# A change to a kernel

A Trainium2 kernel in Tile. Each change is traced through the code before it is run; then its result is given, and at the end why.

## The inputs

From the reference program:

~~~python
kernel_name = 'mk_cond_seq_d4_seqx_r4_1508e6'
~~~

The reference program's inputs, by name, type and shape:

~~~text
x: float32 [32, 256, 256]
cond_2048: float32 [32, 512]
cond_1024: float32 [32, 256]
mask_BxS_ik0: int32 [32, 256]
mask_BxS_ff1: float32 [32, 256]
mask_BxSx1_fk1: float32 [32, 256, 1]
L0_cond_norm_scale: float32 [256]
L0_cond_norm_bias: float32 [256]
L0_cond_Wq: float32 [256, 256]
L0_cond_bq: float32 [256]
L0_cond_Wk: float32 [256, 256]
L0_cond_bk: float32 [256]
L0_cond_Wv: float32 [256, 256]
L0_cond_bv: float32 [256]
L0_cond_film_emb_W: float32 [512, 512]
L0_cond_film_emb_b: float32 [512]
L0_cond_film_norm_scale: float32 [256]
L0_cond_film_norm_bias: float32 [256]
L0_cond_film_out_W: float32 [256, 256]
L0_cond_film_out_b: float32 [256]
L1_cond_norm_w: float32 [256]
L1_cond_norm_b: float32 [256]
L1_cond_q_w: float32 [256, 256]
L1_cond_q_b: float32 [256]
L1_cond_k_w: float32 [256, 256]
L1_cond_k_b: float32 [256]
L1_cond_v_w: float32 [256, 256]
L1_cond_v_b: float32 [256]
L1_cond_emb_w: float32 [512, 512]
L1_cond_emb_b: float32 [512]
L1_cond_sb_norm_w: float32 [256]
L1_cond_sb_norm_b: float32 [256]
L1_cond_out_w: float32 [256, 256]
L1_cond_out_b: float32 [256]
L2_cond_norm1_g: float32 [256]
L2_cond_norm1_b: float32 [256]
L2_cond_norm2_g: float32 [256]
L2_cond_norm2_b: float32 [256]
L2_cond_Wx: float32 [512, 256]
L2_cond_bx: float32 [512]
L2_cond_Wz: float32 [512, 256]
L2_cond_bz: float32 [512]
L2_cond_Wf: float32 [256, 512]
L2_cond_bf: float32 [256]
L2_cond_Wada: float32 [768, 512]
L2_cond_bada: float32 [768]
L2_cond_Wc1: float32 [512, 512]
L2_cond_bc1: float32 [512]
L2_cond_Wc2: float32 [512, 512]
L2_cond_bc2: float32 [512]
L2_cond_Wdbc1: float32 [96, 512]
L2_cond_Wdt1: float32 [512, 64]
L2_cond_bdt1: float32 [512]
L2_cond_Alog1: float32 [512, 16]
L2_cond_Dp1: float32 [512]
L2_cond_Wdbc2: float32 [96, 512]
L2_cond_Wdt2: float32 [512, 64]
L2_cond_bdt2: float32 [512]
L2_cond_Alog2: float32 [512, 16]
L2_cond_Dp2: float32 [512]
L3_cond_ln_w: float32 [256]
L3_cond_ln_b: float32 [256]
L3_cond_Wq: float32 [256, 256]
L3_cond_bq: float32 [256]
L3_cond_Wk: float32 [256, 256]
L3_cond_bk: float32 [256]
L3_cond_Wv: float32 [256, 256]
L3_cond_bv: float32 [256]
L3_cond_W_emb: float32 [512, 512]
L3_cond_b_emb: float32 [512]
L3_cond_ln2_w: float32 [256]
L3_cond_ln2_b: float32 [256]
L3_cond_W_out: float32 [256, 256]
L3_cond_b_out: float32 [256]
~~~

## The kernel

This version passes the check below. Parts that the changes do not touch are left out, as marked.

~~~python
from contextlib import ExitStack
import concourse.bass as bass
import concourse.tile as tile
from concourse import mybir
from concourse.masks import make_identity
from concourse._compat import with_exitstack
F32 = mybir.dt.float32
I32 = mybir.dt.int32
AF = mybir.ActivationFunctionType
ALU = mybir.AluOpType
AX = mybir.AxisListType
# ... lines 12 to 19 stand in the diff
    ("ng2", 2), ("nb2", 2), ("bx", 4), ("bz", 4), ("bc1", 4), ("bc2", 4),
    ("bdt1", 4), ("bdt2", 4), ("dp1", 4), ("dp2", 4),
    ("ng3", 2), ("nb3", 2), ("fg3", 2), ("fb3", 2), ("fe3", 4),
]
_COL = {}
for _n, _w in _COLS:
# ... lines 26 to 43 stand in the diff
    nc.gpsimd.memset(nhalf, -0.5)
    def load(name, shape, src, eng=None, pool=None, **kw):
# ... lines 46 to 56 stand in the diff
    for i, name in enumerate(("bo0", "bo1", "bf", "bo3")):
        r, j = divmod(_ROWS.index(name), 3)
        nc.scalar.dma_start(out=brow[32 * i : 32 * i + 1], in_=a["rows"][r : r + 1, j])
    def bias_row(i):
        at = slice(32 * i, 32 * i + 1)
        return brow[at], ones[at]
    def wtile(name, k, m):
        return const.tile([P, k, m], F32, name="w_" + name)
    def wsrc(name):
        return a[name].rearrange("(k p) m -> p k m", p=P)
    wo = [const.tile([P, 2, 256], F32, name=f"wo{i}") for i in range(3)]
    wfo = wtile("wf", 4, 256)
    blocks = load("blocks", [P, 2, P], a["blocks"])
    w0 = {n: wtile(n + "0", 2, 256) for n in ("wk", "wv", "wq")}
    w3 = {n: wtile(n + "3", 2, 256) for n in ("wk", "wv", "wq")}
    w1 = {"wq": wtile("wq1", 2, 512), "wk": wtile("wk1", 2, 512), "wv": wtile("wv1", 2, 256)}
    wx = wtile("wx", 2, 512)
    wcz = [wtile(f"wcz{d}", 2, 512) for d in range(2)]
    wdm = [wtile(f"wdm{d}", 2, R + 1 + N) for d in range(2)]
    wbt = [wtile(f"wbt{d}", 2, N) for d in range(2)]
    wdp = wtile("wdp", 2, 512)
    wdt = const.tile([R + 1, 2, 512], F32, name="wdt")
    aneg = [const.tile([P, 4, N], F32, name=f"alog{i}") for i in (1, 2)]
    mm = const.tile([2 * B, 3, D], F32, name="mm")
    mod, mb = mm[B : 2 * B], mm[0:B]
# ... lines 82 to 89 stand in the diff
        wraw = {}
        for n in ("wk0", "wv0", "wq0"):
            wraw[n] = load("r" + n, [P, 2, 256], wsrc(n), pool=pre)
        for n, m in (("wq1", 512), ("wk1", 512), ("wv1", 256)):
            wraw[n] = load("r" + n, [P, 2, m], wsrc(n), nc.scalar, pre)
        def col(name, i=None):
            o, w = _COL[name]
            return cols[:, o : o + w] if i is None else cols[:, o + i : o + i + 1]
        cond = load("cond", [B, 512], a["cond"], pool=pre)
        m0i = load("m0i", [B, S], a["mask0"], nc.scalar, pre, dtype=I32)
        m1 = load("m1", [B, S], a["mask1"], nc.scalar, pre)
        m3 = load("m3", [B, S], a["mask3"], nc.scalar, pre)
        wf = {}
        for l in (0, 1, 3):
            wf[l] = load(f"fw{l}", [P, 4, 512], a[f"film{l}"].rearrange("(k p) m -> p k m", p=P), pool=pre, tag="fw", bufs=1)
        for i, n in enumerate(("wo0", "wo1", "wo3")):
            nc.scalar.dma_start(out=wo[i], in_=wsrc(n))
        wraw["wz"] = load("rwz", [P, 2, 512], wsrc("wz"), nc.scalar, pre)
        wc = [load(f"rwc{i}", [P, 4, 512], wsrc(f"wc{i}"), nc.scalar, pre, tag="rwc", bufs=1) for i in (1, 2)]
        wdbc = [load(f"rwdbc{i}", [P, 4, 96], wsrc(f"wdbc{i}"), nc.scalar, pre) for i in (1, 2)]
        for i in (1, 2):
            nc.scalar.dma_start(out=wdt[0:R, i - 1, :], in_=a[f"wdt{i}"])
            nc.scalar.dma_start(out=aneg[i - 1], in_=a[f"alog{i}"].rearrange("(c p) n -> p c n", p=P))
        wraw["wx"] = load("rwx", [P, 2, 512], wsrc("wx"), nc.scalar, pre)
        for n in ("wk3", "wv3", "wq3"):
            wraw[n] = load("r" + n, [P, 2, 256], wsrc(n), nc.scalar, pre)
        nc.scalar.dma_start(out=wfo, in_=wsrc("wf"))
        wada = load("wada", [P, 4, 768], a["wada"].rearrange("(k p) m -> p k m", p=P), nc.sync, pre)
        bada = load("bada", [1, 768], a["bada"], nc.sync, pre)
        g1 = load("g1", [B, D], a["n1g"].to_broadcast([B, D]), nc.sync, pre)
        b1 = load("b1", [B, D], a["n1b"].to_broadcast([B, D]), nc.sync, pre)
        at1 = pre.tile([1, 256], F32, name="at1")
        nc.gpsimd.memset(at1, 0.0)
        nc.gpsimd.memset(at1[:, 255:256], 1.0)
        last = pre.tile([P, P], F32, name="last")
        nc.gpsimd.memset(last, 0.0)
        nc.gpsimd.memset(last[:, P - 1 : P], 1.0)
        at64 = pre.tile([P, R + 1], F32, name="at64")
        nc.gpsimd.memset(at64, 0.0)
        nc.gpsimd.memset(at64[:, R : R + 1], 1.0)
        def fold_of(l):
            f = pre.tile([P, 2, 256], F32, tag="fold", name=f"fold{l}", bufs=2)
            v = pre.tile([P, 1], F32, tag="foldv", name="foldv", bufs=2)
            nc.gpsimd.memset(f, 0.0)
            for k in range(2):
                nc.vector.tensor_scalar(f[:, k, k * P : (k + 1) * P], ident, col(f"ng{l}", k), None, ALU.mult)
            nc.vector.scalar_tensor_tensor(v, ident[:, P - 1 : P], -1.0, col(f"ng{l}", 1), ALU.mult, ALU.mult)
            nc.vector.tensor_scalar(f[:, 1, 0:255], f[:, 1, 0:255], v, None, ALU.add)
# ... lines 138 to 140 left out
        def diag_cols(name):
            t = pre.tile([P, 4, P], F32, tag="dcol", name="dcol", bufs=2)
            nc.vector.tensor_tensor(
                t, ident.unsqueeze(1).to_broadcast([P, 4, P]), col(name).unsqueeze(2).to_broadcast([P, 4, P]), ALU.mult
            )
            return t
        def fold(f, w, m, dst, brow_=None, bcol=None):
            for c in range(2):
                ps = bank()[:, :m]
# ... lines 150 to 154 left out
                if biased and bcol is None:
# ... lines 156 to 161 left out
                nc.any.tensor_copy(dst[:, c, :], ps)
        f = fold_of(0)
        for n in ("wk", "wv", "wq"):
# ... lines 165 to 170 left out
        ps = bank()
# ... lines 172 to 175 left out
        for l in (0, 1, 3):
            ps = bank()
            pv = ps[:, :128].rearrange("p (c b) -> p c b", b=B)
# ... lines 179 to 204 left out
        ps = bank()
        for i in range(3):
            for c in range(2):
                o = (2 * i + c) * B
                nc.tensor.transpose(ps[:, o : o + B], mv_[:, i, c * P : (c + 1) * P], ident[:B, :B])
        nc.vector.tensor_copy(valid.rearrange("p i c b -> p (i c b)"), ps[:, : 6 * B])
        f = fold_of(1)
        fold(f, wraw["wq1"], 512, w1["wq"], bcol="qb1")
        fold(f, wraw["wk1"], 512, w1["wk"], bcol="kb1")
        fold(f, wraw["wv1"], 256, w1["wv"], brow_="bv1")
        ada = pre.tile([B, 768], F32, name="ada")
        for lo, n in ((0, 512), (512, 256)):
            ps = bank()
            for k in range(4):
                nc.tensor.matmul(ps[:B, :n], scT[:, k, :], wada[:, k, lo : lo + n], start=k == 0, stop=False)
            nc.tensor.matmul(ps[:B, :n], ones[0:1, :B], bada[0:1, lo : lo + n], start=False, stop=True)
            nc.vector.tensor_copy(ada[:, lo : lo + n], ps[:B, :n])
        nc.vector.tensor_scalar(ada[:, 256:512], ada[:, 256:512], 1.0, None, ALU.add)
        nc.vector.tensor_tensor(mod[:, 0, :], ada[:, 256:512], g1, ALU.mult)
        nc.vector.tensor_tensor(mod[:, 1, :], ada[:, 256:512], b1, ALU.mult)
        nc.vector.tensor_tensor(mod[:, 1, :], mod[:, 1, :], ada[:, 0:256], ALU.add)
        nc.vector.tensor_copy(mod[:, 2, :], ada[:, 512:768])
        f = fold_of(2)
        wzt = pre.tile([P, 4, 256], F32, name="wzt")
        for e in range(4):
            ps = bank()[:, :256]
# ... lines 231 to 234 left out
            nc.any.tensor_copy(wzt[:, e, :], ps)
        bz = wzt[:, :, 255:256].rearrange("p e o -> p (e o)")
        nc.vector.tensor_tensor(bz, bz, col("bz"), ALU.add)
        dpt = pre.tile([P, 4, 256], F32, name="dpt")
        for d in range(2):
            wct = pre.tile([P, 4, 256], F32, tag="wct", name="wct")
            for e in range(4):
                ps = bank()[:, :256]
# ... lines 243 to 246 left out
                nc.any.tensor_copy(wct[:, e, :], ps)
            bcz = wct[:, :, 255:256].rearrange("p e o -> p (e o)")
            nc.vector.tensor_tensor(bcz, bcz, col(f"bc{d + 1}"), ALU.add)
            for e in range(4):
                if d == 0:
                    nc.vector.tensor_scalar(dpt[:, e, :], wct[:, e, :], col("dp1", e), None, ALU.mult)
                else:
                    nc.vector.scalar_tensor_tensor(
                        dpt[:, e, :], wct[:, e, :], col("dp2", e), dpt[:, e, :], ALU.mult, ALU.add
                    )
            for src_, dst in ((wct, wcz[d]),) if d == 0 else ((wct, wcz[d]), (dpt, wdp)):
                for c in range(2):
                    ps = bank()
                    for e in range(4):
                        nc.tensor.transpose(ps[:, e * P : (e + 1) * P], src_[:, e, c * P : (c + 1) * P], ident)
                    nc.any.tensor_copy(dst[:, c, :], ps)
            for c in range(2):
                ps = bank()[:, :96]
# ... lines 265 to 268 left out
                nc.vector.tensor_copy(wdm[d][:, c, 0:R], ps[:, 0:R])
                nc.vector.tensor_copy(wbt[d][:, c, :], ps[:, R : R + N])
                nc.vector.tensor_copy(wdm[d][:, c, R + 1 :], ps[:, R + N :])
            nc.vector.memset(wdm[d][:, 0, R : R + 1], 0.0)
            nc.vector.tensor_copy(wdm[d][:, 1, R : R + 1], ident[:, P - 1 : P])
            ps = bank()
            nc.tensor.matmul(
                ps[: R + 1], at64, diag_cols(f"bdt{d + 1}").rearrange("p c q -> p (c q)"), start=True, stop=True
            )
            nc.vector.tensor_copy(wdt[R : R + 1, d, :], ps[R : R + 1])
        fold(f, wraw["wx"], 512, wx, bcol="bx")
        nc.vector.tensor_scalar(wfo, wfo, 0.5, None, ALU.mult)
        for t in aneg:
            nc.scalar.activation(t, t, AF.Exp)
            nc.vector.tensor_scalar(t, t, -1.0, None, ALU.mult)
        f = fold_of(3)
# ... lines 285 to 323 stand in the diff
        ps = bank()
# ... lines 325 to 340 stand in the diff
        yield
        return xT
    def tok_proj(xT, w, bias=None, nk=2):
        ps = bank()
# ... lines 345 to 355 stand in the diff
        yn = work(ch, 0)
        normed(yn, y, nm, rs)
        yield
        ps = turn(yn)
# ... lines 360 to 375 stand in the diff
        dh = D // heads
        hc = heads // 2
        kp = bank()
# ... lines 379 to 420 stand in the diff
        qT = copy_of(turn(qe), work(ch, 4))
        yield
        ap = bank()
        lhs, rhs = (kS, vS) if k_first else (vS, kS)
# ... lines 425 to 460 stand in the diff
        yield
# ... lines 462 to 469 stand in the diff
                for j in range(2):
# ... lines 471 to 513 stand in the diff
        for g2 in range(2):
            av = None
            for h8 in range(8):
                h = 8 * g2 + h8
                g, j = divmod(h, 4)
# ... lines 519 to 534 stand in the diff
                yield
            yT = copy_of(av, work(ch, 2))
            yield
# ... lines 538 to 546 stand in the diff
            yield
# ... lines 548 to 659 stand in the diff
        diags[b, d, k] = t
    def scan(b, d):
# ... lines 662 to 738 stand in the diff
        yield from act_of(b)
        if b + 1 < B:
            yield from front(b + 1)
    for _ in front(0):
        pass
    for b in range(B):
        chains = [(back(b - 1), 1)] if b > 0 else []
        chains.append((ahead(b), 2))
        for d in range(2):
            if d == 1:
                while 1 not in state[b] or "act" not in state[b]:
                    next(chains[-1][0])
            for _ in scan(b, d):
                for chain, units in chains:
                    for _ in range(units):
                        next(chain, None)
        for chain, _ in chains:
            for _ in chain:
# ... lines 757 to 762 stand in the diff
    z = {k: np.asarray(v) for k, v in i.items()}
    def heads(w):
        w = w.reshape(-1, 16, 16)
        return np.concatenate([w, np.zeros(w.shape, f)], -1)
    def head_cols(v, one):
        v = heads(v)
        v[:, :, one] = 1.0
        return v.reshape(512)
# ... lines 771 to 787 left out
    at = np.arange(128)
    pat = np.zeros((B, 128), f)
    pat[:, 16::32] = 1.0
    o = {
        "x": z["x"], "cond": z["cond_2048"],
        "mask0": z["mask_BxS_ik0"], "mask1": z["mask_BxS_ff1"], "mask3": z["mask_BxSx1_fk1"].reshape(B, S),
        "cols": np.concatenate([c[n].reshape(w, 128) for n, w in _COLS]).T,
# ... lines 795 to 801 left out
        "wz": z["L2_cond_Wz"].T, "wx": z["L2_cond_Wx"].T, "wf": z["L2_cond_Wf"].T,
# ... lines 803 to 807 left out
        "blocks": np.stack([(at[:, None] // n == at[None] // n).astype(f) for n in (16, 32)], 1),
        "pat": pat,
    }
    return {k: np.ascontiguousarray(v) for k, v in o.items()}
def kernel(**inputs):
# ... lines 813 to 815 left out
    arrays, args = {}, {}
    for name, v in _arrays(inputs).items():
        arrays[f"in_{name}_dram"] = v
        args[name] = nc.dram_tensor(
            f"in_{name}_dram", v.shape, mybir.dt.from_np(v.dtype), kind="ExternalInput"
        ).ap()
    out = nc.dram_tensor("out_0_dram", (B, S, D), F32, kind="ExternalOutput").ap()
    with tile.TileContext(nc) as tc:
        cond_seq_kernel(tc, args, out)
    r = _run(nc, [arrays], core_ids=[0])
    return r.results[0]["out_0_dram"]
~~~

## The check

Each version is built for the chip and then run in the instruction-level simulator with its race detector on. The run must end, and the outputs must be finite and agree with the reference within bounds. A version can fail by a data race, a semaphore race, a deadlock, NaN or inf, wrong values, a read of memory that it has not written, or a refusal by the build. The simulator fills memory that was never written with NaN and refuses most reads of bytes that still belong to an earlier tile. Tile gives a tile its slot at its first write; tiles of one tag take their slots in the order in which the code first writes them, while other ready work may be reordered; a deadlock over slots is found when the kernel is built.

## Change 1, to the kernel above

~~~diff
--- before.py
+++ after.py
@@ -12,8 +12,6 @@
 P = 128
 B, S, D, E, N, R = 32, 256, 256, 512, 16, 64
 EPS = 1e-5
-DIAGS = 9
-HBUFS = 4
 _COLS = [
     ("ng0", 2), ("nb0", 2), ("fg0", 2), ("fb0", 2), ("fe0", 4),
     ("ng1", 2), ("nb1", 2), ("fg1", 2), ("fb1", 2), ("fe1", 4), ("qb1", 4), ("kb1", 4),
@@ -26,18 +24,215 @@
     _COL[_n] = (sum(w for _, w in _COL.values()), _w)
 NCOL = sum(w for _, w in _COLS)
 _ROWS = ["bk0", "bk3", "bq0", "bv0", "bo0", "bv1", "bo1", "bf", "bq3", "bv3", "bo3"]
+_BUFFERS = [
+    ("x", 1, [P, 2, D]), ("x1", 1, [P, 2, D]), ("x2", 2, [P, 2, D]), ("xs", 1, [P, 2, D]), ("gate", 2, [P, D]),
+    ("xT2", 2, [P, 2, S]), ("u", 1, [P, 4, S]), ("dl", 2, [P, 4, S]), ("duT", 4, [P, 2, S]),
+    ("dbc", 1, [R + 1 + N, S]), ("dg", 9, [P, 2, 2, P]), ("cc", 3, [P, 2, S]), ("dA", 2, [P, 1025]),
+    ("h", 4, [P, 2, 2, S]), ("y", 1, [P, 4, S]), ("act", 1, [P, 4, S]),
+    ("qa", 1, [P, 4, S]), ("ka", 1, [P, 4, S]), ("va", 1, [P, 2, 16, 32]), ("ex", 2, [P, 2, S]), ("mT", 1, [16, S]),
+    ("xnf", 1, [P, 2, D]), ("xnb", 1, [P, 2, D]), ("wf", 5, [P, 2, D]), ("wb", 5, [P, 2, D]), ("at", 2, [P, 2, P]),
+    ("x3", 1, [P, 2, D]), ("xo", 1, [P, 2, D]),
+    ("st", 3, [P, 2, 6]), ("mv", 3, [P, 2, 2]), ("rs", 3, [P, 2]), ("nm", 3, [P, 2]), ("km", 3, [P, 2]),
+    ("ks", 3, [P, 2]), ("qm", 2, [P, 32]), ("rq", 2, [P, 32]), ("mx", 2, [P, 2, 16]),
+    ("rd", 2, [P, 2, 8]), ("bt", 2, [P, N // 2, 2, 2]),
+]
+_BANKS = [("dbu", 2, [P, 2, 2, S]), ("yp", 1, [P, 2, S]), ("g", 3, [P, 512])]
+_AHEAD = 700
+class View:
+    def __init__(self, tile_, ap):
+        self.tile, self.ap = tile_, ap
+    @property
+    def shape(self):
+        return self.ap.shape
+    def __getitem__(self, key):
+        return View(self.tile, self.ap[key])
+    def __getattr__(self, name):
+        f = getattr(self.ap, name)
+        return lambda *args, **kw: View(self.tile, f(*args, **kw))
+class Op:
+    __slots__ = ("engine", "name", "args", "kw", "takes", "frees", "after", "left", "next", "cost", "late", "locks", "end")
+class Tile:
+    __slots__ = ("name", "uses", "place", "ops", "pitch")
+def _extent(ap, pitch):
+    (step, n), rest = ap.ap[0], ap.ap[1:]
+    if step == 0 or ap.space != bass.MemoryType.SB:
+        return 0, P, 0, 1 << 30
+    p0, lo = divmod(ap.offset, pitch)
+    hi = lo
+    for st, c in rest:
+        if st < 0:
+            lo += st * (c - 1)
+        else:
+            hi += st * (c - 1)
+    return p0, p0 + (n - 1) * (step // pitch) + 1, lo, hi + 1
+class Engine:
+    def __init__(self, plan, name):
+        self._plan, self._name = plan, name
+    def __getattr__(self, method):
+        return lambda *args, **kw: self._plan.add(self._name, method, args, kw)
+class Plan:
+    def __init__(self, nc):
+        self.nc = nc
+        self.buffers, self.ops = {}, []
+        for name in ("tensor", "vector", "scalar", "gpsimd", "sync"):
+            setattr(self, name, Engine(self, name))
+    def place(self, name, tiles):
+        self.buffers[name] = tiles
+    def tile(self, name):
+        t = Tile()
+        t.name, t.uses, t.place, t.ops = name, [], None, 0
+        ap = self.buffers[name][0][:]
+        t.pitch = ap.ap[0][0]
+        return View(t, ap)
+    def add(self, engine, method, args, kw):
+        op = Op()
+        op.engine, op.name, op.args, op.kw = engine, method, args, kw
+        op.takes, op.frees, op.next, op.left, op.end = [], [], [], 0, None
+        views = [(v, i == 0) for i, v in enumerate(args)] + [(v, k in ("out", "accum_out")) for k, v in kw.items()]
+        before = {}
+        for v, writes in views:
+            if not isinstance(v, View):
+                continue
+            t, e = v.tile, _extent(v.ap, v.tile.pitch)
+            for o, w, x in t.uses:
+                if (w or writes) and o is not op and e[0] < x[1] and x[0] < e[1] and e[2] < x[3] and x[2] < e[3]:
+                    before[id(o)] = o
+            t.uses.append((op, writes, e))
+        for o in before.values():
+            o.next.append(op)
+            op.left += 1
+        op.cost, op.late = _cost(engine, method, views)
+        op.locks = _locks(engine, method, views)
+        self.ops.append(op)
+        return op
+    def emit(self):
+        place(self)
+def _space(v):
+    return "P" if v.tile.name in ("g", "dbu", "yp") else "S" if v.tile.name != "cd" else "D"
+def _elements(v):
+    n = 1
+    for c in v.shape[1:]:
+        n *= c
+    return n
+def _cost(engine, method, views):
+    tiles = [(v, w) for v, w in views if isinstance(v, View)]
+    n = max([_elements(v) for v, w in tiles if w] or [0])
+    if engine == "sync":
+        return 0.06, 2.6
+    if engine == "tensor":
+        if method == "transpose":
+            return 0.11, 0.25
+        return max(0.065, n / 1170), 0.25
+    if engine == "scalar":
+        ptr = sum(1 for v, _ in views if not isinstance(v, (View, float, int)) and getattr(v, "shape", (0, 0))[1:] == (1,))
+        return 0.2 + n / 1400 + 0.05 * ptr, 0.1
+    n = max(_elements(v) for v, _ in tiles)
+    if engine == "gpsimd":
+        if method == "tensor_tensor":
+            return (0.7 if n < 8 else 0.12 + n * 0.00223), 0.1
+        return 0.2 + n / 1000, 0.1
+    if method == "tensor_tensor_scan":
+        return 0.15 + n / 480, 0.08
+    return 0.1 + n / 940, 0.08
+def _locks(engine, method, views):
+    if engine != "vector":
+        return False
+    tiles = [(v, w) for v, w in views if isinstance(v, View)]
+    if any(_space(v) == "P" for v, _ in tiles):
+        return False
+    return method not in ("bn_stats", "bn_aggr", "tensor_reduce", "reciprocal")
+def place(plan):
+    ops, nc = plan.ops, plan.nc
+    for i, op in enumerate(ops):
+        op.after = 0.0
+        seen = set()
+        for v in list(op.args) + list(op.kw.values()):
+            if isinstance(v, View) and id(v.tile) not in seen:
+                seen.add(id(v.tile))
+                v.tile.ops += 1
+                op.takes.append(v.tile)
+    rank = {id(op): i for i, op in enumerate(ops)}
+    free = {name: [(0.0, i) for i in range(len(ts))] for name, ts in plan.buffers.items()}
+    queue = {name: [] for name in plan.buffers}
+    for op in ops:
+        for t in op.takes:
+            if not t.uses:
+                continue
+            t.uses = None
+            queue[t.name].append(t)
+    for ts in queue.values():
+        ts.reverse()
+    until = dict.fromkeys(("tensor", "vector", "scalar", "gpsimd", "sync"), 0.0)
+    ready = [op for op in ops if not op.left]
+    done = 0
+    order = []
+    first = 0
+    while done < len(ops):
+        while ops[first].end is not None:
+            first += 1
+        best = None
+        for op in ready:
+            r = rank[id(op)]
+            if r > first + _AHEAD:
+                continue
+            at = max(op.after, until[op.engine])
+            if op.locks:
+                at = max(at, until["gpsimd"])
+            held = False
+            for t in op.takes:
+                if t.place is None:
+                    n = len(free[t.name])
+                    if not n or (n == 1 and queue[t.name][-1] is not t):
+                        held = True
+                        break
+                    at = max(at, min(free[t.name])[0])
+            if held:
+                continue
+            key = (at if at > until[op.engine] + 0.02 else until[op.engine], r)
+            if best is None or key < best[0]:
+                best = (key, at, op)
+        (_, at, op) = best
+        ready.remove(op)
+        for t in op.takes:
+            if t.place is None:
+                f = min(free[t.name])
+                free[t.name].remove(f)
+                t.place = f[1]
+                ts = queue[t.name]
+                if ts[-1] is t:
+                    while ts and ts[-1].place is not None:
+                        ts.pop()
+        op.end = at + op.cost
+        until[op.engine] = op.end
+        if op.locks:
+            until["gpsimd"] = max(until["gpsimd"], op.end)
+        for t in op.takes:
+            t.ops -= 1
+            if not t.ops:
+                free[t.name].append((op.end + op.late, t.place))
+        for o in op.next:
+            o.after = max(o.after, op.end if o.engine == op.engine and op.engine != "sync" else op.end + op.late)
+            o.left -= 1
+            if not o.left:
+                ready.append(o)
+        order.append(op)
+        done += 1
+    def real(v):
+        if not isinstance(v, View):
+            return v
+        t = plan.buffers[v.tile.name][v.tile.place][:]
+        return bass.AP(t.tensor, v.ap.offset, v.ap.ap)
+    for op in order:
+        getattr(getattr(nc, op.engine), op.name)(
+            *[real(v) for v in op.args], **{k: real(v) for k, v in op.kw.items()}
+        )
+    return order
 @with_exitstack
 def cond_seq_kernel(ctx: ExitStack, tc: tile.TileContext, a: dict, out: bass.AP):
     nc = tc.nc
     PSUM = bass.MemoryType.PSUM
     const = ctx.enter_context(tc.tile_pool(name="const", bufs=1))
-    small = ctx.enter_context(tc.tile_pool(name="small", bufs=3))
-    psU = ctx.enter_context(tc.tile_pool(name="psU", bufs=2, space=PSUM))
-    psY = ctx.enter_context(tc.tile_pool(name="psY", bufs=1, space=PSUM))
-    psG = ctx.enter_context(tc.tile_pool(name="psG", bufs=3, space=PSUM))
     dram = ctx.enter_context(tc.tile_pool(name="dram", bufs=1, space=bass.MemoryType.DRAM))
-    def bank():
-        return psG.tile([P, 512], F32, tag="g", name="g")
     ident = const.tile([P, P], F32, name="ident")
     make_identity(nc, ident)
     nhalf = const.tile([P, 2], F32, name="nhalf")
@@ -46,11 +241,6 @@
         t = (pool or const).tile(shape, kw.pop("dtype", F32), name=name, **kw)
         (eng or nc.sync).dma_start(out=t, in_=src)
         return t
-    x_tiles = {}
-    def load_x(b):
-        t = const.tile([P, 2, D], F32, name="x") if not x_tiles else x_tiles["tile"]
-        nc.sync.dma_start(out=t, in_=a["x"][b].rearrange("(c p) d -> p c d", p=P))
-        x_tiles["tile"] = t
     ones = const.tile([P, P], F32, name="ones")
     nc.gpsimd.memset(ones, 1.0)
     brow = const.tile([P, 256], F32, name="brow")
@@ -82,8 +272,9 @@
     valid = const.tile([P, 3, 2, B], F32, name="valid")
     film = {}
     mrow = dram.tile([B, S], F32, name="mrow")
-    with tc.tile_pool(name="pre", bufs=1) as pre:
-        load_x(0)
+    with tc.tile_pool(name="pre", bufs=1) as pre, tc.tile_pool(name="psS", bufs=4, space=PSUM) as psS:
+        def bank():
+            return psS.tile([P, 512], F32, tag="g", name="g")
         cols = load("cols", [P, NCOL], a["cols"], pool=pre)
         rows = pre.tile([1, 11, 256], F32, name="rows")
         nc.scalar.dma_start(out=rows, in_=a["rows"].rearrange("i j d -> (i j) d")[0:11].unsqueeze(0))
@@ -285,39 +476,43 @@
         for n in ("wk", "wv", "wq"):
             fold(f, wraw[n + "3"], 256, w3[n], brow_="b" + n[1] + "3")
     wk = ctx.enter_context(tc.tile_pool(name="wk", bufs=1))
-    big = ctx.enter_context(tc.tile_pool(name="big", bufs=2))
-    dA_tiles = []
-    for i in range(2):
-        t = big.tile([P, 1025], F32, name=f"dA{i}", bufs=1)
+    ps = ctx.enter_context(tc.tile_pool(name="ps", bufs=1, space=PSUM))
+    q = Plan(nc)
+    for name, n, shape in _BUFFERS:
+        q.place(name, [wk.tile(shape, F32, name=f"{name}{i}") for i in range(n)])
+    for name, n, shape in _BANKS:
+        q.place(name, [ps.tile(shape, F32, name=f"{name}{i}") for i in range(n)])
+    q.place("cd", [dram.tile([N, S], F32, name=f"cd{i}") for i in range(3)])
+    for t in q.buffers["dA"]:
         nc.gpsimd.memset(t[:, 0:1025:256], 0.0)
-        dA_tiles.append(t)
-    va = wk.tile([P, 2, 16, 32], F32, name="va")
-    nc.gpsimd.memset(va, 0.0)
-    nc.gpsimd.memset(va[:, :, :, 16:17], 1.0)
-    xn_tiles = {}
+    for t in q.buffers["va"]:
+        nc.gpsimd.memset(t, 0.0)
+        nc.gpsimd.memset(t[:, :, :, 16:17], 1.0)
     for ch in ("f", "b"):
-        xn_tiles[ch] = wk.tile([P, 2, 256], F32, name=f"xn{ch}")
-        nc.gpsimd.memset(xn_tiles[ch][:, :, 255:256], 1.0)
+        for t in q.buffers["xn" + ch]:
+            nc.gpsimd.memset(t[:, :, 255:256], 1.0)
+    def bank():
+        return q.tile("g")
     def work(ch, slot, cols=D):
-        return wk.tile([P, 2, cols], F32, tag=f"{ch}{slot}", name=f"{ch}{slot}")
+        return q.tile("w" + ch if cols == D else "at")
     def stats(src, negate=True):
-        st = small.tile([P, 2, 6], F32, tag="st", name="st")
-        mv = small.tile([P, 2, 2], F32, tag="mv", name="mv")
-        rs = small.tile([P, 2], F32, tag="rs", name="rs")
+        st = q.tile("st")
+        mv = q.tile("mv")
+        rs = q.tile("rs")
         for c in range(2):
-            nc.vector.bn_stats(st[:, c, :], src[:, c, :])
+            q.vector.bn_stats(st[:, c, :], src[:, c, :])
         for c in range(2):
-            nc.vector.bn_aggr(mv[:, c, :], st[:, c, :])
-        nc.gpsimd.tensor_scalar(rs, mv[:, :, 1], EPS, None, ALU.add)
-        nc.gpsimd.tensor_tensor(rs, rs, nhalf, ALU.pow)
+            q.vector.bn_aggr(mv[:, c, :], st[:, c, :])
+        q.gpsimd.tensor_scalar(rs, mv[:, :, 1], EPS, None, ALU.add)
+        q.gpsimd.tensor_tensor(rs, rs, nhalf, ALU.pow)
         if not negate:
             return mv, rs
-        nm = small.tile([P, 2], F32, tag="nm", name="nm")
-        nc.gpsimd.tensor_scalar(nm, mv[:, :, 0], -1.0, None, ALU.mult)
+        nm = q.tile("nm")
+        q.gpsimd.tensor_scalar(nm, mv[:, :, 0], -1.0, None, ALU.mult)
         return nm, rs
     def normed(dst, src, nm, rs, n=D):
         for c in range(2):
-            nc.gpsimd.tensor_scalar(
+            q.gpsimd.tensor_scalar(
                 dst[:, c, 0:n], src[:, c, 0:n], nm[:, c : c + 1], rs[:, c : c + 1], ALU.add, ALU.mult
             )
     def turn(src):
@@ -325,16 +520,16 @@
         for i in range(2):
             for j in range(2):
                 o = i * 256 + j * P
-                nc.tensor.transpose(ps[:, o : o + P], src[:, j, i * P : (i + 1) * P], ident)
+                q.tensor.transpose(ps[:, o : o + P], src[:, j, i * P : (i + 1) * P], ident)
         return ps
     def flat(t):
         return t.rearrange("p a b -> p (a b)")
     def copy_of(ps, t):
-        nc.scalar.copy(flat(t), ps)
+        q.scalar.copy(flat(t), ps)
         return t
     def norm_T(ch, src, dst=None):
         nm, rs = stats(src)
-        xn = xn_tiles[ch]
+        xn = q.tile("xn" + ch)
         normed(xn, src, nm, rs, D - 1)
         yield
         xT = copy_of(turn(xn), dst or work(ch, 1))
@@ -345,11 +540,11 @@
         for t in range(2):
             o = ps[:, t * 256 : (t + 1) * 256]
             for k in range(nk):
-                nc.tensor.matmul(
+                q.tensor.matmul(
                     o, xT[:, k, t * P : (t + 1) * P], w[:, k, :], start=k == 0, stop=bias is None and k == nk - 1
                 )
             if bias is not None:
-                nc.tensor.matmul(o, bias[1], bias[0], start=False, stop=True)
+                q.tensor.matmul(o, bias[1], bias[0], start=False, stop=True)
         return ps
     def film_out(ch, y, x, l, b, w, bias, dst):
         nm, rs = stats(y)
@@ -360,16 +555,16 @@
         fg, fb = film[l]
         hh = work(ch, 2)
         for c in range(2):
-            nc.scalar.activation(
+            q.scalar.activation(
                 hh[:, c, :], ps[:, c * 256 : (c + 1) * 256], AF.Identity,
                 bias=fb[:, c, b : b + 1], scale=fg[:, c, b : b + 1],
             )
-        nc.scalar.activation(ps, flat(hh), AF.Tanh)
-        yield
-        nc.vector.scalar_tensor_tensor(flat(hh), ps, 1.0, flat(hh), ALU.add, ALU.mult)
+        q.scalar.activation(ps, flat(hh), AF.Tanh)
+        yield
+        q.vector.scalar_tensor_tensor(flat(hh), ps, 1.0, flat(hh), ALU.add, ALU.mult)
         yield
         ps = tok_proj(hh, w, bias)
-        nc.vector.tensor_tensor(flat(dst), ps, flat(x), ALU.add)
+        q.vector.tensor_tensor(flat(dst), ps, flat(x), ALU.add)
         yield
     def linear_attention(ch, x, l, mi, b, w, heads, block, dst, k_first):
         xT = yield from norm_T(ch, x)
@@ -379,42 +574,42 @@
         for c in range(2):
             o = kp[:, c * 256 : (c + 1) * 256]
             for k in range(2):
-                nc.tensor.matmul(o, w["wk"][:, k, c * P : (c + 1) * P], xT[:, k, :], start=k == 0, stop=False)
-            nc.tensor.matmul(o, ident[0:B, b : b + 1].to_broadcast([B, P]), mb[:, mi, :], start=False, stop=True)
-        yield
-        km = small.tile([P, 2], F32, tag="km", name="km")
-        ks = small.tile([P, 2], F32, tag="ks", name="ks")
-        nc.vector.tensor_reduce(km, kp.rearrange("p (c s) -> p c s", c=2), AX.X, ALU.max, negate=True)
-        nc.gpsimd.tensor_scalar(km, km, 1e29, None, ALU.min)
+                q.tensor.matmul(o, w["wk"][:, k, c * P : (c + 1) * P], xT[:, k, :], start=k == 0, stop=False)
+            q.tensor.matmul(o, ident[0:B, b : b + 1].to_broadcast([B, P]), mb[:, mi, :], start=False, stop=True)
+        yield
+        km = q.tile("km")
+        ks = q.tile("ks")
+        q.vector.tensor_reduce(km, kp.rearrange("p (c s) -> p c s", c=2), AX.X, ALU.max, negate=True)
+        q.gpsimd.tensor_scalar(km, km, 1e29, None, ALU.min)
         ek = work(ch, 0)
         for c in range(2):
-            nc.scalar.activation(
+            q.scalar.activation(
                 ek[:, c, :], kp[:, c * 256 : (c + 1) * 256], AF.Exp, bias=km[:, c : c + 1], scale=1.0,
                 accum_out=ks[:, c : c + 1],
             )
-        nc.vector.reciprocal(ks, ks)
+        q.vector.reciprocal(ks, ks)
         if not k_first:
             for c in range(2):
-                nc.gpsimd.tensor_scalar(ek[:, c, :], ek[:, c, :], ks[:, c : c + 1], None, ALU.mult)
+                q.gpsimd.tensor_scalar(ek[:, c, :], ek[:, c, :], ks[:, c : c + 1], None, ALU.mult)
         yield
         qp = tok_proj(xT, w["wq"])
         nh = 2 * heads
-        qm = small.tile([P, nh], F32, tag="qm", name="qm")
-        rq = small.tile([P, nh], F32, tag="rq", name="rq")
+        qm = q.tile("qm")[:, 0:nh]
+        rq = q.tile("rq")[:, 0:nh]
         qe = work(ch, 3)
         pv = qp.rearrange("p (h d) -> p h d", d=dh)
-        nc.vector.tensor_reduce(qm, pv, AX.X, ALU.max)
-        nc.vector.tensor_tensor(
+        q.vector.tensor_reduce(qm, pv, AX.X, ALU.max)
+        q.vector.tensor_tensor(
             qe.rearrange("p t (h d) -> p (t h) d", d=dh), pv, qm.unsqueeze(2).to_broadcast([P, nh, dh]), ALU.subtract
         )
-        nc.scalar.activation(qe, qe, AF.Exp)
+        q.scalar.activation(qe, qe, AF.Exp)
         yield
         kS = copy_of(turn(ek), work(ch, 2))
         yield
         vS = work(ch, 0)
         vp = tok_proj(xT, w["wv"])
         for t in range(2):
-            nc.scalar.activation(
+            q.scalar.activation(
                 vS[:, t, :], vp[:, t * 256 : (t + 1) * 256], AF.Copy, bias=0.0, scale=valid[:, mi, t, b : b + 1]
             )
         yield
@@ -425,36 +620,36 @@
         for c in range(2):
             sl = slice(c * P, (c + 1) * P)
             for s in range(2):
-                nc.tensor.matmul(ap[:, sl], lhs[:, s, sl], rhs[:, s, sl], start=s == 0, stop=s == 1)
+                q.tensor.matmul(ap[:, sl], lhs[:, s, sl], rhs[:, s, sl], start=s == 0, stop=s == 1)
         for t in range(2):
             for c in range(2):
                 o = 256 + t * heads + c * hc
-                nc.tensor.matmul(
+                q.tensor.matmul(
                     ap[:, o : o + hc], qT[:, c, t * P : (t + 1) * P], blocks[:, block, 0:P:dh], start=True, stop=True
                 )
         at = work(ch, 5, P)
         if k_first:
             for c in range(2):
-                nc.vector.scalar_tensor_tensor(
+                q.vector.scalar_tensor_tensor(
                     at[:, c, :], ap[:, c * P : (c + 1) * P], ks[:, c : c + 1], blocks[:, block, :],
                     ALU.mult, ALU.mult,
                 )
         else:
-            nc.vector.tensor_tensor(
+            q.vector.tensor_tensor(
                 at, ap[:, :256].rearrange("p (c d) -> p c d", c=2),
                 blocks[:, block : block + 1, :].to_broadcast([P, 2, P]), ALU.mult,
             )
-        nc.vector.reciprocal(rq, ap[:, 256 : 256 + nh])
+        q.vector.reciprocal(rq, ap[:, 256 : 256 + nh])
         yield
         yp = bank()
         for t in range(2):
             for c in range(2):
                 o = t * 256 + c * P
-                nc.tensor.matmul(
+                q.tensor.matmul(
                     yp[:, o : o + P], qT[:, c, t * P : (t + 1) * P], at[:, c, :], start=True, stop=True
                 )
         y = work(ch, 1)
-        nc.vector.tensor_tensor(
+        q.vector.tensor_tensor(
             y.rearrange("p t (h d) -> p (t h) d", d=dh), yp.rearrange("p (h d) -> p h d", d=dh),
             rq.unsqueeze(2).to_broadcast([P, nh, dh]), ALU.mult,
         )
@@ -462,8 +657,8 @@
         yield from film_out(ch, y, x, l, b, wo[0 if l == 0 else 2], bias_row(0 if l == 0 else 3), dst)
     def attention(ch, x, b, dst):
         xT = yield from norm_T(ch, x)
-        qa = wk.tile([P, 4, S], F32, name="qa")
-        ka = wk.tile([P, 4, S], F32, name="ka")
+        qa = q.tile("qa")
+        ka = q.tile("ka")
         for dst_, w in ((ka, w1["wk"]), (qa, w1["wq"])):
             for g2 in range(2):
                 ps = bank()
@@ -471,43 +666,44 @@
                     g = 2 * g2 + j
                     o = ps[:, j * 256 : (j + 1) * 256]
                     for k in range(2):
-                        nc.tensor.matmul(
+                        q.tensor.matmul(
                             o, w[:, k, g * P : (g + 1) * P], xT[:, k, :], start=k == 0, stop=k == 1
                         )
                 copy_of(ps, dst_[:, 2 * g2 : 2 * g2 + 2, :])
                 yield
             if dst_ is ka:
-                nc.sync.dma_start(
+                q.sync.dma_start(
                     out=ka[16:P:32], in_=mrow[b : b + 1, :].unsqueeze(1).to_broadcast([4, 4, S])
                 )
+        va = q.tile("va")
         vp = tok_proj(xT, w1["wv"])
         for t in range(2):
-            nc.scalar.activation(
+            q.scalar.activation(
                 va[:, t, :, 0:16], vp[:, t * 256 : (t + 1) * 256].rearrange("p (h d) -> p h d", d=16),
                 AF.Copy, bias=0.0, scale=valid[:, 1, t, b : b + 1],
             )
         yield
-        mx = small.tile([P, 2, 16], F32, tag="mx", name="mx", bufs=2)
-        mT = wk.tile([16, S], F32, name="mT")
+        mx = q.tile("mx")
+        mT = q.tile("mT")
         for h in range(16):
             g, j = divmod(h, 4)
             r = slice(32 * j, 32 * j + 17)
             ps = bank()
             for t in range(2):
-                nc.tensor.matmul(
+                q.tensor.matmul(
                     ps[:, t * 256 : (t + 1) * 256], qa[r, g, t * P : (t + 1) * P], ka[r, g, :], start=True, stop=True
                 )
-            nc.vector.tensor_reduce(
+            q.vector.tensor_reduce(
                 mx[:, :, h], ps.rearrange("p (t s) -> p t s", t=2), AX.X, ALU.max, negate=True
             )
             if h % 2:
                 yield
         ps = bank()
         for t in range(2):
-            nc.tensor.transpose(ps[:16, t * P : (t + 1) * P], mx[:, t, :], ident)
-        nc.scalar.copy(mT, ps[:16, :256])
+            q.tensor.transpose(ps[:16, t * P : (t + 1) * P], mx[:, t, :], ident)
+        q.scalar.copy(mT, ps[:16, :256])
         for g in range(4):
-            nc.sync.dma_start(out=qa[17:P:32, g, :], in_=mT[4 * g : 4 * g + 4, :])
+            q.sync.dma_start(out=qa[17:P:32, g, :], in_=mT[4 * g : 4 * g + 4, :])
         yield
         yield
         y = work(ch, 1)
@@ -519,16 +715,16 @@
                 r = slice(32 * j, 32 * j + 18)
                 ps = bank()
                 for m in range(2):
-                    nc.tensor.matmul(
+                    q.tensor.matmul(
                         ps[:, m * 256 : (m + 1) * 256], ka[r, g, m * P : (m + 1) * P], qa[r, g, :],
                         start=True, stop=True,
                     )
-                ex = wk.tile([P, 2, S], F32, name="ex", bufs=2)
-                nc.scalar.activation(flat(ex), ps, AF.Exp)
+                ex = q.tile("ex")
+                q.scalar.activation(flat(ex), ps, AF.Exp)
                 if av is None:
                     av = bank()
                 for m in range(2):
-                    nc.tensor.matmul(
+                    q.tensor.matmul(
                         av[32 * j : 32 * j + 32, (h8 // 4) * 256 : (h8 // 4 + 1) * 256], va[:, m, h, :], ex[:, m, :],
                         start=m == 0, stop=m == 1,
                     )
@@ -538,9 +734,9 @@
             ps = turn(yT)
             yield
             pv = ps.rearrange("p (t h d) -> p t h d", t=2, d=32)
-            rd = small.tile([P, 2, 8], F32, tag="rd", name="rd")
-            nc.vector.reciprocal(rd, pv[:, :, :, 16])
-            nc.vector.tensor_tensor(
+            rd = q.tile("rd")
+            q.vector.reciprocal(rd, pv[:, :, :, 16])
+            q.vector.tensor_tensor(
                 y[:, :, g2 * P : (g2 + 1) * P].rearrange("p t (h d) -> p t h d", d=16), pv[:, :, :, 0:16],
                 rd.unsqueeze(3).to_broadcast([P, 2, 8, 16]), ALU.mult,
             )
@@ -548,112 +744,111 @@
         yield from film_out(ch, y, x, 1, b, wo[1], bias_row(1), dst)
     state = {}
     def front(b):
-        x0 = x_tiles["tile"]
-        x1 = wk.tile([P, 2, D], F32, name="x1")
+        x0 = q.tile("x")
+        q.sync.dma_start(out=x0, in_=a["x"][b].rearrange("(c p) d -> p c d", p=P))
+        x1 = q.tile("x1")
         yield from linear_attention("f", x0, 0, 0, b, w0, 16, 0, x1, False)
-        if b + 1 < B:
-            load_x(b + 1)
-        x2 = wk.tile([P, 2, D], F32, name="x2", bufs=2)
+        x2 = q.tile("x2")
         yield from attention("f", x1, b, x2)
         sel = ident[B : 2 * B, B + b : B + b + 1].to_broadcast([B, P])
         mv, rs = stats(x2, negate=False)
         gh = bank()
-        nc.tensor.matmul(gh, sel, mod[:, 0:2, :].rearrange("b i d -> b (i d)"), start=True, stop=True)
-        xs = wk.tile([P, 2, D], F32, name="xs")
+        q.tensor.matmul(gh, sel, mod[:, 0:2, :].rearrange("b i d -> b (i d)"), start=True, stop=True)
+        xs = q.tile("xs")
         for c in range(2):
-            nc.vector.scalar_tensor_tensor(
+            q.vector.scalar_tensor_tensor(
                 xs[:, c, :], x2[:, c, :], mv[:, c, 0:1], gh[:, 0:256], ALU.subtract, ALU.mult
             )
-            nc.vector.scalar_tensor_tensor(
+            q.vector.scalar_tensor_tensor(
                 xs[:, c, :], xs[:, c, :], rs[:, c : c + 1], gh[:, 256:512], ALU.mult, ALU.add
             )
         yield
         gp = bank()
-        nc.tensor.matmul(gp[:, :256], sel, mod[:, 2, :], start=True, stop=True)
-        gate = wk.tile([P, D], F32, name="gate", bufs=2)
-        nc.scalar.copy(gate, gp[:, :256])
-        xT = wk.tile([P, 2, S], F32, name="xT2", bufs=2)
+        q.tensor.matmul(gp[:, :256], sel, mod[:, 2, :], start=True, stop=True)
+        gate = q.tile("gate")
+        q.scalar.copy(gate, gp[:, :256])
+        xT = q.tile("xT2")
         yield from norm_T("f", xs, xT)
-        nc.gpsimd.tensor_tensor(xs, xs, gate.unsqueeze(1).to_broadcast([P, 2, D]), ALU.mult)
-        nc.gpsimd.tensor_tensor(x2, x2, xs, ALU.add)
+        q.gpsimd.tensor_tensor(xs, xs, gate.unsqueeze(1).to_broadcast([P, 2, D]), ALU.mult)
+        q.gpsimd.tensor_tensor(x2, x2, xs, ALU.add)
         state[b] = {"x": x2, "gate": gate, "xT": xT}
         yield from project(b, 0)
     def project(b, d):
         xT = state[b]["xT"]
         ps = bank()
         for k in range(2):
-            nc.tensor.matmul(ps[: R + 1 + N, :256], wdm[d][:, k, :], xT[:, k, :], start=k == 0, stop=k == 1)
+            q.tensor.matmul(ps[: R + 1 + N, :256], wdm[d][:, k, :], xT[:, k, :], start=k == 0, stop=k == 1)
         for t in range(2):
             for k in range(2):
-                nc.tensor.matmul(
+                q.tensor.matmul(
                     ps[:, 256 + t * N : 256 + (t + 1) * N], xT[:, k, t * P : (t + 1) * P], wbt[d][:, k, :],
                     start=k == 0, stop=k == 1,
                 )
-        dbc = big.tile([R + 1 + N, S], F32, name="dbc", bufs=1)
-        bt = small.tile([P, N // 2, 2, 2], F32, tag="bt", name="bt", bufs=2)
-        nc.scalar.copy(dbc, ps[: R + 1 + N, :256])
-        nc.vector.tensor_copy(
+        dbc = q.tile("dbc")
+        bt = q.tile("bt")
+        q.scalar.copy(dbc, ps[: R + 1 + N, :256])
+        q.vector.tensor_copy(
             bt, ps[:, 256 : 256 + 2 * N].rearrange("p (t k j) -> p k t j", t=2, j=2)
         )
-        cd = dram.tile([N, S], F32, tag="cd", name="cd", bufs=2)
-        nc.sync.dma_start(out=cd, in_=dbc[R + 1 :, :])
-        yield
-        u = big.tile([P, 4, S], F32, name="u", bufs=1)
+        cd = q.tile("cd")
+        q.sync.dma_start(out=cd, in_=dbc[R + 1 :, :])
+        yield
+        u = q.tile("u")
         for e2 in range(2):
             ps = bank()
             for j in range(2):
                 e = 2 * e2 + j
                 for k in range(2):
-                    nc.tensor.matmul(
+                    q.tensor.matmul(
                         ps[:, j * 256 : (j + 1) * 256], wcz[d][:, k, e * P : (e + 1) * P], xT[:, k, :],
                         start=k == 0, stop=k == 1,
                     )
             copy_of(ps, u[:, 2 * e2 : 2 * e2 + 2, :])
             yield
-        dl = big.tile([P, 4, S], F32, name="dl")
+        dl = q.tile("dl")
         zs = []
         for e2 in range(2):
             ps = bank()
             for j in range(2):
                 e = 2 * e2 + j
-                nc.tensor.matmul(
+                q.tensor.matmul(
                     ps[:, j * 256 : (j + 1) * 256], wdt[:, d, e * P : (e + 1) * P], dbc[0 : R + 1, :],
                     start=True, stop=True,
                 )
             zs.append(ps)
         for e2 in range(2):
-            nc.scalar.activation(flat(dl[:, 2 * e2 : 2 * e2 + 2, :]), zs[e2], AF.Softplus)
-        yield
-        nc.gpsimd.tensor_tensor(u, u, dl, ALU.mult)
+            q.scalar.activation(flat(dl[:, 2 * e2 : 2 * e2 + 2, :]), zs[e2], AF.Softplus)
+        yield
+        q.gpsimd.tensor_tensor(u, u, dl, ALU.mult)
         duT = []
         for e2 in range(2):
             yield
             ps = turn(u[:, 2 * e2 : 2 * e2 + 2, :])
-            duT.append(copy_of(ps, big.tile([P, 2, S], F32, name="duT", bufs=4)))
+            duT.append(copy_of(ps, q.tile("duT")))
         state[b][d] = (bt, cd, dl, duT)
         yield
     def act_of(b):
         xT = state[b]["xT"]
-        act = big.tile([P, 4, S], F32, name="act", bufs=1)
+        act = q.tile("act")
         state[b]["act"] = act
         for e2 in range(2):
             ps = bank()
             for j in range(2):
                 e = 2 * e2 + j
                 for k in range(2):
-                    nc.tensor.matmul(
+                    q.tensor.matmul(
                         ps[:, j * 256 : (j + 1) * 256], wx[:, k, e * P : (e + 1) * P], xT[:, k, :],
                         start=k == 0, stop=k == 1,
                     )
             dst = flat(act[:, 2 * e2 : 2 * e2 + 2, :])
-            nc.scalar.activation(dst, ps, AF.Tanh, bias=0.0, scale=0.5)
-            nc.vector.scalar_tensor_tensor(dst, dst, 1.0, ps, ALU.add, ALU.mult)
+            q.scalar.activation(dst, ps, AF.Tanh, bias=0.0, scale=0.5)
+            q.vector.scalar_tensor_tensor(dst, dst, 1.0, ps, ALU.add, ALU.mult)
             yield
     diags = {}
     def diag(b, d, k):
         bt = state[b][d][0]
-        t = big.tile([P, 2, 2, P], F32, name="dg", bufs=DIAGS)
-        nc.gpsimd.affine_select(
+        t = q.tile("dg")
+        q.gpsimd.affine_select(
             out=t.rearrange("p t n q -> p (t n) q"),
             in_=bt[:, k].rearrange("p t n -> p (t n)").unsqueeze(2).to_broadcast([P, 4, P]), pattern=[[0, 4], [-1, P]], compare_op=ALU.is_equal, fill=0.0, base=0, channel_multiplier=1,
         )
@@ -662,77 +857,77 @@
         s = state[b]
         bt, cd, dl, duT = s[d]
         if d == 0:
-            s["y"] = big.tile([P, 4, S], F32, name="y", bufs=1)
+            s["y"] = q.tile("y")
         y = s["y"]
         for cp in range(2):
-            yp = psY.tile([P, 2, S], F32, name="yp")
+            yp = q.tile("yp")
             yf = yp.rearrange("p c s -> p (c s)")
             ysl = flat(y[:, 2 * cp : 2 * cp + 2, :])
             if d == 0:
                 for c in range(2):
                     e = 2 * cp + c
                     for k in range(2):
-                        nc.tensor.matmul(
+                        q.tensor.matmul(
                             yp[:, c, :], wdp[:, k, e * P : (e + 1) * P], s["xT"][:, k, :],
                             start=c == 0 and k == 0, stop=False,
                         )
             else:
-                nc.tensor.matmul(yf, ident, ysl, start=True, stop=False)
+                q.tensor.matmul(yf, ident, ysl, start=True, stop=False)
             for k in range(N // 2):
                 if cp == 0 and (b, d, k) not in diags:
                     diag(b, d, k)
                 dg = diags[b, d, k] if cp == 0 else diags.pop((b, d, k))
-                cc = big.tile([P, 2, S], F32, name="cc", bufs=3)
-                nc.sync.dma_start(out=cc, in_=cd[2 * k : 2 * k + 2, :].partition_broadcast(P))
-                dbu = psU.tile([P, 2, 2, S], F32, name="dbu")
+                cc = q.tile("cc")
+                q.sync.dma_start(out=cc, in_=cd[2 * k : 2 * k + 2, :].partition_broadcast(P))
+                dbu = q.tile("dbu")
                 for c in range(2):
                     for t in range(2):
-                        nc.tensor.matmul(
+                        q.tensor.matmul(
                             dbu[:, c, :, t * P : (t + 1) * P], duT[cp][:, t, c * P : (c + 1) * P],
                             dg[:, t].rearrange("p n q -> p (n q)"), start=True, stop=True,
                         )
-                dA = dA_tiles[k % 2]
+                dA = q.tile("dA")
                 for c in range(2):
                     for j in range(2):
                         o = (2 * c + j) * S + 1
-                        nc.scalar.activation(
+                        q.scalar.activation(
                             dA[:, o : o + S - 1], dl[:, 2 * cp + c, 1 - d : S - d], AF.Exp, bias=0.0,
                             scale=aneg[d][:, 2 * cp + c, 2 * k + j : 2 * k + j + 1],
                         )
-                h = big.tile([P, 2, 2, S], F32, name="h", bufs=HBUFS)
+                h = q.tile("h")
                 hf = h.rearrange("p c n s -> p (c n s)")
                 uf = dbu.rearrange("p c n s -> p (c n s)")
                 if d == 0:
-                    nc.vector.tensor_tensor_scan(hf, dA[:, 0:1024], uf, 0.0, ALU.mult, ALU.add)
+                    q.vector.tensor_tensor_scan(hf, dA[:, 0:1024], uf, 0.0, ALU.mult, ALU.add)
                 else:
-                    nc.vector.tensor_tensor_scan(
+                    q.vector.tensor_tensor_scan(
                         hf[:, ::-1], dA[:, 1:1025][:, ::-1], uf[:, ::-1], 0.0, ALU.mult, ALU.add
                     )
                 hn = h.rearrange("p c n s -> p c (n s)")
-                nc.gpsimd.tensor_tensor(
+                q.gpsimd.tensor_tensor(
                     hn, hn, cc.rearrange("p n s -> p (n s)").unsqueeze(1).to_broadcast([P, 2, 2 * S]), ALU.mult
                 )
                 for n in range(2):
-                    nc.tensor.matmul(
+                    q.tensor.matmul(
                         yp, ident, h[:, :, n, :], start=False, stop=k == N // 2 - 1 and n == 1
                     )
                 yield
             if d == 0:
-                nc.scalar.copy(ysl, yf)
+                q.scalar.copy(ysl, yf)
             else:
-                nc.vector.tensor_tensor(ysl, yf, flat(s["act"][:, 2 * cp : 2 * cp + 2, :]), ALU.mult)
+                q.vector.tensor_tensor(ysl, yf, flat(s["act"][:, 2 * cp : 2 * cp + 2, :]), ALU.mult)
     def back(b):
         s = state.pop(b)
         ps = tok_proj(s["y"], wfo, bias_row(2), nk=4)
-        x3 = wk.tile([P, 2, D], F32, name="x3")
-        nc.vector.tensor_tensor(
+        x3 = q.tile("x3")
+        q.vector.tensor_tensor(
             x3, ps.rearrange("p (c d) -> p c d", c=2), s["gate"].unsqueeze(1).to_broadcast([P, 2, D]), ALU.mult
         )
-        nc.gpsimd.tensor_tensor(x3, x3, s["x"], ALU.add)
-        yield
-        xo = wk.tile([P, 2, D], F32, name="xo")
+        q.gpsimd.tensor_tensor(x3, x3, s["x"], ALU.add)
+        yield
+        xo = q.tile("xo")
         yield from linear_attention("b", x3, 3, 2, b, w3, 8, 1, xo, True)
-        nc.sync.dma_start(out=out[b].rearrange("(c p) d -> p c d", p=P), in_=xo)
+        q.sync.dma_start(out=out[b].rearrange("(c p) d -> p c d", p=P), in_=xo)
         yield
     def ahead(b):
         yield from project(b, 1)
@@ -757,6 +952,8 @@
                 pass
     for _ in back(B - 1):
         pass
+    with tc.manual_schedule():
+        q.emit()
 def _arrays(i):
     import numpy as np
     f = np.float32
~~~

### Trace

1. The hunks, in order.
 - Constants: `DIAGS` and `HBUFS` go. `_BUFFERS`, `_BANKS` and `_AHEAD` arrive, with the classes View, Op, Tile, Engine and Plan and the function `place`.
 - Setup: the pools small, psU, psY, psG and big go, with `load_x`. The setup `bank()` moves to pool psS, 4 banks, closed with pre.
 - Main part: each buffer is one fixed tile in wk, ps or dram. `nc.` becomes `q.` and records operations instead of issuing them.
 - `work` slots become shared sets: "wf" and "wb" of 5, "at" of 2. `xn`, `va`, `dA` and `x` become planned buffers; cd goes from 2 to 3, qm, rq and rd from 3 to 2.
 - End: `with tc.manual_schedule(): q.emit()` issues the recorded operations in the computed order.

2. PSUM space. psS takes 4 banks and closes before pool ps opens. In ps, dbu is [P,2,2,256] fp32 = 4 KiB = 2 banks, twice, so 4; yp is 1; g is 3. The sum is 8, the count the Trainium skill gives per partition in its PSUM page. It fits. In SBUF the sets hold the same counts as the former tags (dg 9, h 4, cc 3, five work slots per chain), and x only moves from const to wk, so growth is nil apart from small tiles that shrink.

3. Does the recorded graph keep every hazard? `add` compares each View with all earlier uses of its tile when `(w or writes)` and the extents meet. Writes are argument 0, `out` and `accum_out`. `reciprocal(ks, ks)` records a write and a read of one op; `o is not op` skips itself. The Exp with `accum_out=ks[:, c : c + 1]` is a write, and the later reciprocal reads columns 0 to 2, so both halves precede it. `affine_select(out=..., in_=...)` is a write by name.

4. Are extents too narrow? For `qa[17:P:32, g, :]`, p0 = 17, n = 4, step 32 rows: 17 to 114. The matmul operand `qa[r, g, :]` with j = 3 covers 96 to 114. They meet, so the DMA precedes it. For `ka[16:P:32]` the range is 16 to 113, and the scores operand at j = 3 covers 96 to 113. For `mv[:, :, 1]`, rest is [[2,2]], lo = 1, hi = 4: it meets both bn_aggr writes. For `dA[:, 1:1025][:, ::-1]` the offset is 1024 and the step -1, so lo becomes 1 and hi 1025. All cover the bytes touched.

5. PSUM accumulation: `_extent` returns the whole tile outside SBUF, so all matmuls into one bank are chained in recorded order. In `tok_proj`, half 0 completes its accumulation before half 1's start clears the bank's bits. In `scan`, yp starts only at c = 0 and k = 0, and the rest follow in order. The flag rules therefore see the former sequence.

6. Physical slots: a tile frees its place when `t.ops` reaches zero, i.e. its last op has been put in `order`; a successor is placed later, hence issued later. The emitted stream touches real Tile tiles, so same-slot hazards appear in program order and Tile derives the semaphores; the kernel emits no semaphore operation. `manual_schedule` is not described, so its inner behaviour is not decided by the printed lines.

7. Persistent bytes. dA: both tiles get zero at columns 0, 256, 512, 768, 1024; activations write from `o = (2 * c + j) * S + 1` for 255 columns: 1–255, 257–511, 513–767, 769–1023. The zeros survive whichever of the two is placed. va: column 16 is one, the rest zero, and only 0:16 is written. xnf and xnb: column 255 is one and `normed` stops at D - 1. No unwritten byte is read.

8. `dst or work(ch, 1)` with a View: neither `__bool__` nor `__len__` is on the class, and instance `__getattr__` is not consulted, so it is true. `dst_ is ka` compares the same object. `emit` calls `place(self)`, which resolves to the module function. Closed.

9. Slot sets in recorded order. linear_attention holds at most 3 of 5 (xT, ek, qe; then xT, qe, kS, since turn(ek) comes before kS is taken). Attention holds y with yT, then y with yn. g: av plus a score bank in front, one bank in back: 3. zs takes two while back keeps one: 3. dg: 8 live at the end of cp 0, ninth free. The recorded order itself fits.

10. Can reordering in `place` strand a slot so that `best` stays None? A tile not at the head of its queue needs two free places, so the head keeps one. The first unfinished op is always ready, and its unplaced tile is the queue head. Trouble needs early tiles that hold all but one g bank, with the last going to a long holder.

11. Early g holders: `gh` reads only constants, so in front(0) it is taken while x is still in its DMA; free goes 3 to 2. `gp` is also constant-only, 2 to 1, but gate has 2 places and the copy frees gp at once. During attention(0): gh, av, one cycling score bank. The score bank needs only ex to be released, so av finishes and gh is read. Not stuck.

12. Steady state. act_of banks wait for act, zs banks for dl, turned banks for duT; each of those is released by scan, which uses dbu and yp and no g. u copies wait for the previous u, whose turns lie earlier in the queue and use the kept slot. A later gate waits for back's x3, whose tok_proj precedes that av in the queue. ap needs turn(qe), which has a lower rank and is ready earlier, as qe is done before vS. With gh and av held, back's banks pass singly through the third. No cycle is found, though the whole simulation over 32 rows cannot be run by hand.

13. y: back(b-1) reads y in its first step, after one scan yield; the new y is first written at the end of cp 0. Recorded order releases before it takes.

14. Weighing: hazards, persistent bytes and space close. The riskiest new access is the early claim of g banks, closed by `if not n or (n == 1 and queue[t.name][-1] is not t)` together with scan using no g. What remains is a slot dead end in `place` or a refusal of an undescribed builder call. The forecast is a pass.

Verdict before the run: it passes the check (chance of passing: 75 in 100).

### Result

The version passed the check.

## Why change 1 passed

A near version produced NaN or inf:

~~~text
NonfiniteError: cd0_714 has 65536 nan elements, 100%
~~~

From that version to this one:

~~~diff
--- before.py
+++ after.py
@@ -53,11 +53,10 @@
     __slots__ = ("engine", "name", "args", "kw", "takes", "frees", "after", "left", "next", "cost", "late", "locks", "end")
 class Tile:
-    __slots__ = ("name", "uses", "place", "ops")
-def _extent(ap):
+    __slots__ = ("name", "uses", "place", "ops", "pitch")
+def _extent(ap, pitch):
     (step, n), rest = ap.ap[0], ap.ap[1:]
-    at = ap.offset
-    pitch = max(step, 1)
-    lo = at % pitch if step else at
-    p0 = at // pitch if step else 0
+    if step == 0 or ap.space != bass.MemoryType.SB:
+        return 0, P, 0, 1 << 30
+    p0, lo = divmod(ap.offset, pitch)
     hi = lo
     for st, c in rest:
@@ -66,5 +65,5 @@
         else:
             hi += st * (c - 1)
-    return p0, p0 + n, lo, hi + 1
+    return p0, p0 + (n - 1) * (step // pitch) + 1, lo, hi + 1
 class Engine:
     def __init__(self, plan, name):
@@ -83,5 +82,7 @@
         t = Tile()
         t.name, t.uses, t.place, t.ops = name, [], None, 0
-        return View(t, self.buffers[name][0][:])
+        ap = self.buffers[name][0][:]
+        t.pitch = ap.ap[0][0]
+        return View(t, ap)
     def add(self, engine, method, args, kw):
         op = Op()
@@ -93,5 +94,5 @@
             if not isinstance(v, View):
                 continue
-            t, e = v.tile, _extent(v.ap)
+            t, e = v.tile, _extent(v.ap, v.tile.pitch)
             for o, w, x in t.uses:
                 if (w or writes) and o is not op and e[0] < x[1] and x[0] < e[1] and e[2] < x[3] and x[2] < e[3]:
~~~

The easiest place to break is `_extent` on the DRAM tile `cd`. `q.sync.dma_start(out=cd, in_=dbc[R + 1 :, :])` writes it with a row pattern, while `in_=cd[2 * k : 2 * k + 2, :].partition_broadcast(P)` reads it with a leading step of 0.

The near version split the write by its own step: partitions 0 to 16, columns 0 to 256. For the broadcast it kept the flat offset: `lo = at % pitch if step else at` gives 512k. At k = 0 the ranges meet. At k = 1 the read covers 512 to 1024 and misses 0 to 256, so `add` records no edge, and `place` may order the read before the write. The calls then reach Tile in that wrong order.

The message fits: `cd0_714` has 65536 NaN elements, which is 128 × 2 × 256, one whole broadcast operand, 100% unwritten. It does not name the pair; k ≥ 1 is the likely one.

In the passing version `if step == 0 or ap.space != bass.MemoryType.SB:` returns the whole tile for both, so every read follows the write. The deciding rule, that both extents must use one coordinate system, comes from the code.

The old split also gave `qa[17:P:32, g, :]` partitions 0 to 4 and, at g = 0, columns from 17408, which miss the columns of the matmul operand (0 to 256). The new pitch puts it at 17 to 114. That fault was not run separately.

On a chip. No chip run of this version is shown, and a pass in the simulator leaves that open.

The trace in hindsight. Steps 3 to 5 decided it: the recorded edges, the strided extents (17 to 114, 1 to 1025) and "returns" of the whole tile outside SBUF. Step 5 applied that only to PSUM; no step tested `cd`, the pair the near version broke, and step 14 put the risk in g banks.

False, step 5: "yp starts only at c = 0 and k = 0". That holds for d = 0; for d = 1 `q.tensor.matmul(yf, ident, ysl, start=True, stop=False)` starts it.

Step 6 left `manual_schedule` open and step 12 guessed over 32 rows. The pass settles that the build accepts the call and that `place` found no dead end with these costs.

To carry over. Where a kernel records its own dependencies from access patterns, compare the computed extents of each writer and reader pair, DRAM broadcasts and stepped partitions included, and check that both sides are measured in the same coordinates.
